# A change to a kernel

A Trainium2 kernel in raw Bass. Each change is traced through the code before it is run; then its result is given, and at the end why.

## The inputs

From the reference program:

~~~python
kernel_name = 'mk_prb_d2_jaxref_r8_1f216a'
~~~

The reference program's inputs, by name, type and shape:

~~~text
L0_attn_x: float32 [8, 512, 128]
L0_attn_Wq: float32 [128, 128]
L0_attn_Wk: float32 [128, 128]
L0_attn_Wv: float32 [128, 128]
L0_attn_Wproj: float32 [128, 128]
L0_attn_lambda_q1: float32 [4]
L0_attn_lambda_k1: float32 [4]
L0_attn_lambda_q2: float32 [4]
L0_attn_lambda_k2: float32 [4]
L0_ffn_weight: float32 [128, 128]
L0_ffn_bias: float32 [128]
L1_attn_Wq: float32 [128, 128]
L1_attn_Wk: float32 [128, 128]
L1_attn_Wv: float32 [128, 128]
L1_attn_Wo: float32 [128, 128]
L1_attn_bo: float32 [128]
L1_ffn_Wqkv: float32 [6, 128, 3072]
L1_ffn_q_scale: float32 [6, 64]
L1_ffn_k_scale: float32 [6, 64]
L1_ffn_Wo: float32 [6, 1024, 128]
L1_ffn_ln_g: float32 [6, 128]
L1_ffn_ln_b: float32 [6, 128]
L1_ffn_W1: float32 [6, 128, 682]
L1_ffn_b1: float32 [6, 682]
L1_ffn_W2: float32 [6, 341, 128]
L1_ffn_b2: float32 [6, 128]
~~~

## The kernel

This version passes the check below. Parts that the changes do not touch are left out, as marked.

~~~python
from contextlib import ExitStack
import numpy as np
import concourse.bass as bass
from concourse import mybir
F32 = mybir.dt.float32
BF16 = mybir.dt.bfloat16
ALU = mybir.AluOpType
ACT = mybir.ActivationFunctionType
AX = mybir.AxisListType
P = 128
D = 128
B = 8
T = 512
NT = T // P
SLOTS = NT + 1
NEG = -1e30
H = 16
HD = D // H
HV0 = 2 * HD
NV0 = H // 2
PAD = 32
GH = P // PAD
# ... lines 23 to 28 stand in the diff
WIN = 32
NW = P // WIN
DI = int(D * 4 * 2 / 3)
DCH = 3
DLAST = DI - 2 * P
LAMBDA_INIT = 0.8 - 0.6 * float(np.exp(-0.3 * 1))
MAGIC = 1.5 * 2.0 ** 23
PAIRS = B // 2
XO = 48
C_ID, C_SH, C_ED, C_TRI, C_WIN, C_WIN0 = 0, 128, 256, 384, 512, 576
C_ROT = C_WIN0 + 2 * WIN
C_XP = C_ROT + 2 * NT * HD
C_ALL = C_XP + 4 * NT * DH
def constants():
# ... lines 43 to 54 left out
    f = 1.0 / 10000.0 ** (np.arange(0, HD, 2) / HD)
# ... lines 56 to 59 left out
    half = np.arange(0, DH, 2)
    a = pos[:, :, None] * (1.0 / 10000.0 ** (half / DH))
    s = ((half + 0.4 * DH) / (1.4 * DH)) ** ((pos[:, :, None] - T // 2) / (WIN // 2))
# ... lines 63 to 67 left out
def program(nc, x, consts, wqkv0, wproj0, wff0, rows0, wqkv1, wo1, wqkv, wo, qkscale, w1, w2, cols, b2, out):
    with ExitStack() as outer:
        def sb(name, shape, dt=F32, ctx=outer):
            return ctx.enter_context(nc.sbuf_tensor(name, shape, dt))
        PS = outer.enter_context(nc.psum_tensor("PS", [P, 8, 512], F32))
        CT = sb("CT", [P, C_ALL])
        ident = CT[:, C_ID:C_ID + P]
        identb = sb("identb", [P, P], BF16)
        winb = sb("winb", [P, 2, 2 * WIN], BF16)
        trib = sb("trib", [P, P], BF16)
# ... lines 78 to 83 stand in the diff
        def rsqrt(link, y, v, t):
            link(nc.vector.tensor_scalar(y.bitcast(I32), v.bitcast(I32), -0.5, float(0x5F3759DF), ALU.mult, ALU.add))
            for _ in range(3):
                link(nc.vector.tensor_tensor(t, y, y, ALU.mult))
                link(nc.vector.scalar_tensor_tensor(out=t, in0=t, scalar=-0.5, in1=v, op0=ALU.mult, op1=ALU.mult))
                link(nc.vector.scalar_tensor_tensor(out=y, in0=t, scalar=1.5, in1=y, op0=ALU.add, op1=ALU.mult))
# ... lines 90 to 94 left out
        def phase(ctx):
            mine = used[:]
            used.clear()
            def clear():
                with nc.Block() as block:
                    @block.gpsimd
                    def _(pool):
                        for s in mine:
                            pool.sem_clear(s)
            ctx.callback(clear)
            return ctx.enter_context(nc.Block())
        def normalise_rows(block, src, sem, sums, sqs, loaded=None):
            s_sum, s_cen, s_sq, s_ch = sem
            mean, var, inv, tmp = (sums[:, i] for i in range(4))
            @block.vector
            def _(dve):
                n = [0]
                def link(ins):
                    n[0] += 1
                    ins.then_inc(s_ch, 1)
                    dve.wait_ge(s_ch, n[0])
                wide = lambda z: z.unsqueeze(2).to_broadcast([P, NT, D])
                for b in range(B):
                    s = src[:, b * NT:b * NT + NT, :]
                    if loaded is not None:
                        dve.wait_ge(loaded[b], 16)
                    link(dve.tensor_reduce(mean[:, b, :], s, AX.X, ALU.add))
                    link(dve.tensor_scalar(mean[:, b, :], mean[:, b, :], -1.0 / D, None, ALU.mult))
                    dve.tensor_tensor(XL[:, b, 1:SLOTS, :], s, wide(mean[:, b, :]), ALU.add).then_inc(s_cen, 1)
                    if b:
                        dve.wait_ge(s_sq, b)
                        dve.tensor_reduce(var[:, b - 1, :], sqs[:, (b - 1) % 2, :, :], AX.X, ALU.add).then_inc(s_sum, 1)
                dve.wait_ge(s_sq, B)
                link(dve.tensor_reduce(var[:, B - 1, :], sqs[:, (B - 1) % 2, :, :], AX.X, ALU.add))
                dve.wait_ge(s_sum, B - 1)
                flat = lambda z: z.rearrange("p b t -> p (b t)")
                link(dve.tensor_scalar(flat(var), flat(var), 1.0 / D, 1e-5, ALU.mult, ALU.add))
# ... lines 132 to 136 left out
            @block.scalar
            def _(act):
                for b in range(B):
                    act.wait_ge(s_cen, b + 1)
                    if b >= 2:
                        act.wait_ge(s_sum, b - 1)
                    act.activation(sqs[:, b % 2, :, :], XL[:, b, 1:SLOTS, :], ACT.Square).then_inc(s_sq, 1)
        W1q = sb("W1q", [P, 3 * D])
        WO1 = sb("WO1", [P, D])
# ... lines 146 to 152 stand in the diff
            WP0 = sb("WP0", [P, D], F32, ctx)
            WF0 = sb("WF0", [P, D], F32, ctx)
            WFT = sb("WFT", [P, D], F32, ctx)
            lam = sb("lam", [P, 8], F32, ctx)
            xs = sb("xs", [P, NT, D], F32, ctx)
            xT = sb("xT", [P, T], F32, ctx)
            rms = sb("rms", [P, 3, NT, 2 * H], F32, ctx)
            SP = sb("SP", [P, 2, NT, H, 3, HD], BF16, ctx)
            QT = sb("QT", [P, H, T], BF16, ctx)
            KT = sb("KT", [P, H, T], BF16, ctx)
            V1 = sb("V1", [P, NT, NV0, PAD], F32, ctx)
            PT = sb("PT", [P, PTN, NT * T], F32, ctx)
# ... lines 165 to 170 stand in the diff
            Y = sb("Y", [P, NT, D], F32, ctx)
            yt = sb("yt", [P, NT, GH, HV0], F32, ctx)
            rec = sb("rec", [P, 2, NT, GH], F32, ctx)
            YT = sb("YT", [P, T], F32, ctx)
            xd = sb("xd", [P, NT, D], F32, ctx)
            xdT = sb("xdT", [P, T], F32, ctx)
# ... lines 177 to 180 left out
            with ExitStack() as c2:
                def sem(name):
                    return scoped(c2, name)
# ... lines 184 to 187 left out
                block = phase(c2)
                @block.sync
                def _(sp):
                    xv = x.rearrange("b (t p) d -> p b t d", p=P)
                    for b in range(B):
                        sp.dma_start(X0[:, b * NT:b * NT + NT, :], xv[:, b]).then_inc(s_ld[b], 16)
                    for dst, src in ((CT, consts), (W0, wqkv0), (WP0, wproj0), (WF0, wff0), (ROWS, rows0), (W1q, wqkv1), (WO1, wo1)):
                        sp.dma_start(dst[:, :], src).then_inc(s_cst, 16)
                    sp.wait_ge(s_cst, 7 * 16)
                @block.gpsimd
                def _(pool):
                    pool.memset(QT[:, :, :], 0.0).then_inc(s_mem, 1)
                    pool.memset(KT[:, :, :], 0.0).then_inc(s_mem, 1)
                    pool.memset(V1[:, :, :, :], 0.0).then_inc(s_mem, 1)
                    for b in range(B):
                        pool.memset(XL[:, b, 0, :], 0.0).then_inc(s_mem, 1)
                    pool.wait_ge(s_mem, 3 + B)
                    pool.memset(V1[:, :, :, HV0:HV0 + 1], 1.0)
                normalise_rows(block, X0, names, sums, sqs, s_ld)
            with ExitStack() as c2:
                def sem(name):
                    return scoped(c2, name)
                s_lam = sem("lambda_chain")
                s_exp = sem("lambda_exp")
                block = phase(c2)
                @block.vector
                def _(dve):
                    dve.tensor_copy(identb[:, :], ident)
                    dve.tensor_copy(winb[:, :, :].rearrange("p a r -> p (a r)"), CT[:, C_WIN:C_ROT])
                    dve.tensor_copy(trib[:, :], CT[:, C_TRI:C_TRI + P])
                    dve.tensor_tensor(qa[:, 0:8], lamv[:, 0:8], lamv[:, 8:16], ALU.mult).then_inc(s_lam, 1)
                    dve.wait_ge(s_lam, 1)
                    dve.tensor_reduce(lam[:, 0:2], qa[:, 0:8].rearrange("p (a c) -> p a c", a=2), AX.X, ALU.add).then_inc(s_lam, 1)
                    dve.wait_ge(s_exp, 1)
                    dve.tensor_tensor(lam[:, 4:5], lam[:, 3:4], lam[:, 2:3], ALU.subtract).then_inc(s_lam, 1)
                    dve.wait_ge(s_lam, 3)
                    dve.tensor_scalar(lam[:, 5:6], lam[:, 4:5], -LAMBDA_INIT, None, ALU.add).then_inc(s_lam, 1)
                @block.scalar
                def _(act):
                    act.wait_ge(s_lam, 2)
                    act.activation(lam[:, 2:4], lam[:, 0:2], ACT.Exp).then_inc(s_exp, 1)
# ... lines 229 to 254 left out
            with ExitStack() as c2:
                def sem(name):
                    return scoped(c2, name)
                s_ch, s_wt = sem("wquant_chain"), sem("wquant_transposed")
                block = phase(c2)
                @block.vector
                def _(dve):
                    n = [0]
                    def link(ins):
                        n[0] += 1
                        ins.then_inc(s_ch, 1)
                        dve.wait_ge(s_ch, n[0])
                    link(fake_quant(link, WF0[:, :], WF0[:, :], 4))
                    dve.wait_ge(s_wt, 1)
                    dve.tensor_copy(WFT[:, :], PS[:, 0, 0:P])
                @block.tensor
                def _(pe):
                    pe.wait_ge(s_ch, NQ)
                    pe.transpose(PS[:, 0, 0:P], WF0[:, :], ident).then_inc(s_wt, 1)
            def attention():
                with ExitStack() as c2:
                    def sem(name):
                        return scoped(c2, "a0_" + name)
                    s_xs, s_xT, s_xTr, s_qkv = sem("xs"), sem("xT"), sem("xT_sbuf"), sem("qkv")
                    s_sq, s_spl, s_ch = sem("squares"), sem("parts"), sem("dve_chain")
                    s_qkp = sem("qk_repeated")
                    s_qt, s_qe, s_ke = sem("qk_transposed"), sem("qT_sbuf"), sem("kT_sbuf")
                    s_sc, s_ex, s_pv, s_pve = sem("scores"), sem("exps"), sem("values_summed"), sem("sums_sbuf")
                    s_yg, s_yn = sem("group_transposed"), sem("group_normal")
                    s_yt, s_ye, s_xd, s_xt, s_xe = sem("y_transposed"), sem("yT_sbuf"), sem("xd"), sem("xd_transposed"), sem("xdT_sbuf")
                    s_pr, s_bt = sem("projected"), sem("batch_done")
                    block = phase(c2)
                    hv = HV0
                    scale = float(HD) ** -0.5
                    STEPS = NG + 2
                    NC = 43
                    def keys(jt):
                        return (0, T, 2 * T, T + 3 * P)[jt], jt * P
                    @block.gpsimd
                    def _(pool):
                        pool.memset(spare[:, 0:1], 0.0).then_inc(s_xT, 1)
                        pool.memset(spare[:, 1:2], 0.0).then_inc(s_bt, 1)
                        with loop(pool, 0, B) as b:
                            pool.wait_ge(s_xT, b + 1)
                            pool.tensor_copy(xs[:, :, :], XL[:, b, 1:SLOTS, :]).then_inc(s_xs, 1)
                    @block.tensor
                    def _(pe):
                        with loop(pe, 0, B) as b:
# ... lines 303 to 335 left out
                            def values(g, jt):
# ... lines 337 to 340 left out
                                for i in range(GH):
                                    h = GH * g + i
                                    at, q0 = keys(jt)
# ... lines 344 to 378 left out
                    def _(act):
                        with loop(act, 0, B) as b:
# ... lines 381 to 384 left out
                            for i in range(H // 2):
                                act.wait_ge(s_qt, b * H + 2 * i + 1)
                                b0 = 4 * (i % 2)
                                act.activation(QT[0:KS, 2 * i:2 * i + 2, :], PS[0:KS, b0:b0 + 2, :], ACT.Copy).then_inc(s_qe, 1)
                            def sums_out(g):
                                act.wait_ge(s_pv, b * NG + g + 1)
                                if g:
                                    act.wait_ge(s_yg, b * NG + g)
                                act.activation(OT[:, :], PS[:, 6, :], ACT.Copy).then_inc(s_pve, 1)
                            for st in range(STEPS):
                                ge = st
                                if ge < NG:
                                    for k in range(GH):
                                        h = GH * ge + k
                                        if ge >= 2 and k == 0:
                                            act.wait_ge(s_pv, b * NG + ge - 1)
                                        act.wait_ge(s_sc, b * H + h + 1)
                                        n = 10 * P
                                        act.activation(PT[:, h % PTN, 0:n],
                                                       PS[:, 3 * (h % 2):3 * (h % 2) + 3, :].rearrange("p k n -> p (k n)")[:, 0:n],
                                                       ACT.Exp, scale=scale).then_inc(s_ex, 1)
# ... lines 406 to 408 left out
                            act.activation(xdT[:, :], PS[:, 1, :], ACT.Copy).then_inc(s_xe, 1)
                            act.wait_ge(s_yt, b + 1)
                            act.activation(YT[:, :], PS[:, 0, :], ACT.Copy).then_inc(s_ye, 1)
                    @block.vector
                    def _(dve):
                        with loop(dve, 0, B) as b:
                            n = [0]
                            def link(ins):
                                n[0] += 1
                                ins.then_inc(s_ch, 1)
                                dve.wait_ge(s_ch, b * NC + n[0])
                            def parts(src, rest, to):
                                for i in range(3):
                                    for k, r in enumerate(rest):
                                        ins = nc.vector.tensor_copy(to(i, k), r if i else src[k])
                                    if i < 2:
                                        link(ins)
                                        for k, r in enumerate(rest):
                                            ins = nc.vector.tensor_tensor(r, r if i else src[k], to(i, k), ALU.subtract)
                                        link(ins)
                                return ins
# ... lines 430 to 444 left out
                            half = HD // 2
# ... lines 446 to 451 left out
                            parts(both(q4), both(q4), split).then_inc(s_spl, 1)
# ... lines 453 to 460 left out
                            for i in range(H // 2):
                                dve.wait_ge(s_qt, b * H + 2 * i + 2)
                                b0 = 4 * (i % 2) + 2
                                nc.vector.tensor_copy(KT[0:KS, 2 * i:2 * i + 2, :], PS[0:KS, b0:b0 + 2, :]).then_inc(s_ke, 1)
                            fake_quant(link, XL[:, b, 1:SLOTS, :].rearrange("p t d -> p (t d)"),
                                       xd[:, :, :].rearrange("p t d -> p (t d)"), 16).then_inc(s_xd, 1)
                            def outputs(g):
                                dve.wait_ge(s_yg, b * NG + g + 1)
                                o = PS[:, 7, :].rearrange("p (t h e) -> p t h e", t=NT, h=GH)
                                den, rc = o[:, :, :, hv], rec[:, g % 2, :, :]
                                link(nc.vector.reciprocal(rc, den))
                                h0 = GH * (g % 2)
                                yo = Y[:, :, h0 * hv:(h0 + GH) * hv].rearrange("p t (h e) -> p t h e", e=hv)
                                rw = rc.unsqueeze(3).to_broadcast([P, NT, GH, hv])
                                if g >= 2:
                                    link(nc.vector.tensor_tensor(yt[:, :, :, :], o[:, :, :, 0:hv], rw, ALU.mult))
                                    ins = nc.vector.scalar_tensor_tensor(out=yo, in0=yt[:, :, :, :], scalar=nlam, in1=yo,
                                                                         op0=ALU.mult, op1=ALU.add)
                                else:
                                    ins = nc.vector.tensor_tensor(yo, o[:, :, :, 0:hv], rw, ALU.mult)
                                ins.then_inc(s_yn, 1)
# ... lines 482 to 484 left out
                            pr = qn[:, 0:2, :].rearrange("p a (t d) -> p (a t) d", d=D)
                            link(nc.vector.tensor_tensor(pr, PS[:, 2, :].rearrange("p (t d) -> p t d", d=D),
                                                         bias0.unsqueeze(1).to_broadcast([P, NT, D]), ALU.add))
                            tiles = lambda z: z[:, :, :].rearrange("p (b t) d -> p b t d", b=B)[:, b]
                            nc.vector.tensor_tensor(tiles(X1), tiles(X0), pr, ALU.add).then_inc(s_bt, 1)
                            assert n[0] == NC, n[0]
# ... lines 491 to 512 stand in the diff
                names = [sem(n) for n in ("ln1_sum", "ln1_centred", "ln1_sq", "ln1_chain")]
                s_v0 = sem("v_zeroed")
# ... lines 515 to 541 stand in the diff
                XT_, Q_, K_, V_ = range(4)
# ... lines 543 to 556 stand in the diff
                        claim(s_pe, n)
                        if item == XT_:
# ... lines 559 to 569 stand in the diff
                    for item in (XT_, Q_, K_, V_):
                        prep(0, item)
# ... lines 572 to 637 stand in the diff
                        n = NG * b + item + 1
                        act.wait_ge(s_pm, n)
# ... lines 640 to 651 stand in the diff
                                act.wait_ge(s_pv, NT * NG * (b - 1))
                            ins = act.activation(V2[:, b % 2, :, :, 0:HD], PS[:, 7, :].rearrange("p (t h e) -> p t h e", t=NT, e=HD), ACT.Copy)
                        ins.then_inc(s_pe, 1)
                    for item in (XT_, Q_, K_, V_):
                        prep(0, item)
                    for t in range(SLOTS1):
                        b, j = t // NG, t % NG
                        for k in range(TILES):
                            m, s, kt, g = later(t, k)
                            if 0 <= m < GROUPS * TILES:
# ... lines 662 to 685 stand in the diff
                    def link(ins):
# ... lines 687 to 752 stand in the diff
            QK = sb("QK", [P, 2, DH], F32, ctx)
            WA = sb("WA", [P, 2 * DI], F32, ctx)
            WB = sb("WB", [P, DCH, D], F32, ctx)
            COL = sb("COL", [P, 2 + 2 * DCH], F32, ctx)
            B2 = sb("B2", [P, D], F32, ctx)
            TC = sb("TC", [P, NT, 2, DH], F32, ctx)
# ... lines 759 to 765 left out
            R = two("ls_r", [P, 2 * INNER])
# ... lines 767 to 778 left out
            PR, PRT = Q[1][:, 0:INNER], Q[1][:, INNER:]
            Y, YT = R[1][:, 0:INNER], R[1][:, INNER:]
            def sem(name):
                return scoped(ctx, name)
# ... lines 783 to 797 left out
            s_so, s_mx, s_sub, s_ex = sem("local_scores"), sem("row_max"), sem("less_max"), sem("local_exp")
# ... lines 799 to 806 left out
            TILES = B * NT
            block = phase(ctx)
# ... lines 809 to 837 left out
            S_BANK, PT_BANK, O_BANK, O_LAST, W_BANK, X_BANK = (6, 7), (4, 5), (0, 1), (4, 5), 0, 1
            @block.sync
            def _(sp):
                with loop(sp, 0, DEPTH) as l:
                    sp.wait_ge(free_attn, l + 1)
                    sp.dma_start(WQ[:, :], wqkv[l]).then_inc(w_attn, 16)
                    for a in range(2):
                        for e in range(2):
                            sp.dma_start(WO[e * DH:e * DH + DH, a * 4:a * 4 + 4, :], wo[l][a * DH:a * DH + DH, e:H // 2:2, :]).then_inc(w_attn, 16)
                    sp.dma_start(QK[:, :, :], qkscale[l].rearrange("p (a e) -> p a e", a=2)).then_inc(w_attn, 16)
                    sp.wait_ge(free_ffn, l + 1)
                    sp.dma_start(WA[:, :], w1[l]).then_inc(w_ffn, 16)
                    sp.dma_start(WB[:, :, :], w2[l]).then_inc(w_ffn, 16)
                    sp.dma_start(COL[:, :], cols[l]).then_inc(w_ffn, 16)
                    sp.dma_start(B2[:, :], b2[l]).then_inc(w_ffn, 16)
                    def slot(front, mid, back, order):
                        if front:
# ... lines 855 to 860 left out
                            for e in range(2):
                                at = e * DH
# ... lines 863 to 873 left out
            def _(pool):
# ... lines 875 to 890 left out
                with loop(pool, 0, DEPTH) as l:
# ... lines 892 to 900 left out
                    def slot(front, mid, back, order):
                        if front:
# ... lines 903 to 905 left out
                            scale = lambda a: rn[:, q, a * H:a * H + H].unsqueeze(2).to_broadcast([P, H, DH])
# ... lines 907 to 911 left out
                            def link(ins):
                                step[0] += 1
                                ins.then_inc(s_nw, 1)
                                pool.wait_ge(s_nw, (n - 1) * NP + step[0])
# ... lines 916 to 940 left out
            def _(pe):
                def shift(s, at, b, done):
                    src = XL
# ... lines 944 to 946 left out
                with loop(pe, 0, DEPTH) as l:
# ... lines 948 to 951 left out
                    def prep(b):
                        pe.wait_ge(s_xc, 16 * (l * (B - 1) + b))
                        rows_up(xs[0])
# ... lines 955 to 959 left out
                    def slot(front, mid, back, order):
                        if front:
                            fb, ft, nf = front
                            nf = l * TILES + nf + 1
                            rows = xsT[0][:, XO - 1 + ft * P:XO - 1 + ft * P + P]
# ... lines 965 to 1018 left out
                        if back:
# ... lines 1020 to 1025 left out
                            for i in range(H // 2):
                                for e in range(2):
                                    r = slice(e * DH, e * DH + DH)
                                    o, at = (banks(O_BANK[e]), i * (DH + 1)) if i < H // 2 - 1 else (banks(O_LAST[e]), 0)
# ... lines 1030 to 1061 left out
                    def layer(p, more):
# ... lines 1063 to 1068 left out
                        for part, done, after in ((1, f_g, f_xe), (0, f_a, f_ge)):
                            for s in range(2):
# ... lines 1071 to 1073 left out
                                for c in range(DCH):
                                    k = P if c < DCH - 1 else DLAST
                                    at = part * DI + c * P
# ... lines 1077 to 1092 left out
            def _(act):
                with loop(act, 0, DEPTH) as l:
                    def prep(b):
                        act.wait_ge(s_xt, l * B + b + 1)
                        act.activation(xsT[0][0:DH, XO - 1:XO - 1 + T], banks(X_BANK)[0:DH], ACT.Copy)
                        act.activation(xsT[0][DH:P, XO:XO + T], banks(X_BANK)[DH:P], ACT.Copy).then_inc(s_xe, 1)
# ... lines 1099 to 1302 left out
            def _(dve):
                for b in range(B):
                    o = X1[:, b * NT:b * NT + NT, :]
                    dve.tensor_tensor(o, o, XL[:, b, 1:SLOTS, :], ALU.add).then_inc(s_f, 1)
            @block.sync
            def _(sp):
                ov = out.rearrange("b (t p) d -> p b t d", p=P)
                for b in range(B):
                    sp.wait_ge(s_f, b + 1)
                    sp.dma_start(ov[:, b], X1[:, b * NT:b * NT + NT, :]).then_inc(s_o, 16)
                sp.wait_ge(s_o, 16 * B)
# ... lines 1314 to 1344 left out
~~~

## The check

Each version is built for the chip and then run in the instruction-level simulator with its race detector on. The run must end, and the outputs must be finite and agree with the reference within bounds. A version can fail by a data race, a semaphore race, a deadlock, NaN or inf, wrong values, a read of memory that it has not written, or a refusal by the build. The simulator fills memory that was never written with NaN and refuses most reads of bytes that still belong to an earlier tile.

## Change 1, to the kernel above

~~~diff
--- before.py
+++ after.py
@@ -23,6 +23,8 @@
 NG = H // GH
 PTN = 2 * GH
 KS = 9 * HD
+MROW = 96
+RING = 4
 DEPTH = 6
 DH = 64
 INNER = H * DH
@@ -78,6 +80,7 @@
         spare = sb("spare", [P, 2])
         X1 = sb("X1", [P, B * NT, D])
         XL = sb("XL", [P, B, SLOTS, D])
+        scratch = nc.dram_tensor("scratch", (2, 2, 3, P, T), BF16, kind="Internal").ap()
         I32 = mybir.dt.int32
         def loop(eng, start, stop):
             return nc.Fori(start, stop, engines=bass.OrderedEngineSet([eng.engine]), hint_back_edge=True)
@@ -146,7 +149,6 @@
         ROWS = sb("ROWS", [P, 2 * D + 16])
         bias0, bias1, lamv = ROWS[:, 0:D], ROWS[:, D:2 * D], ROWS[:, 2 * D:]
         sums = sb("sums", [P, 4, B, NT])
-        sqs = sb("sqs", [P, 2, NT, D])
         with ExitStack() as ctx:
             X0 = sb("X0", [P, B * NT, D], F32, ctx)
             W0 = sb("W0", [P, 3 * D], F32, ctx)
@@ -165,6 +167,7 @@
             half = NT * T // 2
             sq, ra = (PT[:, 0, i * half:(i + 1) * half].rearrange("p (t c) -> p t c", t=NT) for i in range(2))
             qn = PT[:, 1, 0:half].rearrange("p (t c) -> p t c", t=NT)
+            sqs = PT[:, 1, half:].rearrange("p (a t d) -> p a t d", a=2, t=NT)
             PK = PT[:, 2:5, :].rearrange("p a n -> p (a n)")[:, 0:NT * H * KS].bitcast(BF16)
             PK = PK.rearrange("p (a n k) -> p a n k", a=2, k=KS)
             OT = sb("OT", [P, T], F32, ctx)
@@ -491,22 +494,23 @@
             attention()
         with ExitStack() as ctx:
             PT = sb("PT1", [P, 2, GH, NT, T], F32, ctx)
-            QT = sb("QT1", [P, 2, T], F32, ctx)
-            KZ = sb("KZ", [P, 2, NG, T], F32, ctx)
+            QT = sb("QT1", [P, RING, GH, T], BF16, ctx)
+            KT = sb("KT1", [P, RING, GH, T], BF16, ctx)
+            QP = sb("QP", [P, 3, T], BF16, ctx)
+            KP = sb("KP", [P, 3, T], BF16, ctx)
+            QR = sb("QR", [P, T], F32, ctx)
+            KR = sb("KR", [P, T], F32, ctx)
             V2 = sb("V2", [P, 2, NT, H, PAD], F32, ctx)
             xT = sb("xT1", [P, T], F32, ctx)
-            KR = sb("KR", [P, T], F32, ctx)
-            mxs = sb("mxs", [P, 2, NT, GH], F32, ctx)
+            mxs = sb("mxs", [P, 2, GH, NT], F32, ctx)
             MXS = sb("MXS", [P, 2, NT, GH, PAD], BF16, ctx)
             MXT = sb("MXT", [P, 2, T], BF16, ctx)
-            ONE = sb("ONE", [P, P], BF16, ctx)
             OT = sb("OT1", [P, T], F32, ctx)
             Y = sb("Y1", [P, NT, D], F32, ctx)
             YT = sb("YT1", [P, T], F32, ctx)
             pr = sb("pr", [P, NT, D], F32, ctx)
             rec = sb("rec1", [P, NT, GH], F32, ctx)
-            hsum = sb("hsum", [P, H], F32, ctx)
-            mk = sb("mk", [P, NG], F32, ctx)
+            sqs = PT[:, 0, 0:2, 0, :].rearrange("p a (t d) -> p a t d", d=D)
             with ExitStack() as c2:
                 def sem(name):
                     return scoped(c2, name)
@@ -515,27 +519,33 @@
                 block = phase(c2)
                 @block.gpsimd
                 def _(pool):
-                    pool.memset(MXS[:, :, :, :, :], 0.0)
-                    pool.memset(ONE[:, :], 1.0)
+                    pool.memset(MXS[:, :, :, :, :], 0.0).then_inc(s_v0, 1)
+                    pool.wait_ge(s_v0, 1)
+                    pool.memset(QT[MROW - PAD:MROW, :, :, :], 0.0).then_inc(s_v0, 1)
+                    pool.wait_ge(s_v0, 2)
+                    pool.memset(KT[MROW - PAD:MROW, :, :, :], 1.0).then_inc(s_v0, 1)
+                    pool.wait_ge(s_v0, 3)
                     pool.memset(V2[:, :, :, :, :], 0.0).then_inc(s_v0, 1)
-                    pool.wait_ge(s_v0, 1)
+                    pool.wait_ge(s_v0, 4)
                     pool.memset(V2[:, :, :, :, HD:HD + 1], 1.0)
                 normalise_rows(block, X1, names, sums, sqs)
             with ExitStack() as c2:
                 def sem(name):
                     return scoped(c2, "a1_" + name)
                 s_mp, s_mx, s_ms = sem("scores_for_max"), sem("max_taken"), sem("max_parts")
-                s_mt, s_me = sem("max_transposed"), sem("max_sbuf")
+                s_mt, s_me, s_mr = sem("max_transposed"), sem("max_sbuf"), sem("max_rows")
                 s_sc, s_ex = sem("scores"), sem("exps")
                 s_pv, s_oe, s_og, s_yn = sem("values_summed"), sem("sums_sbuf"), sem("sums_transposed"), sem("group_normal")
-                s_pm, s_pe, s_kz, s_mk = sem("prep_matmul"), sem("prep_sbuf"), sem("keys_masked"), sem("head_masks")
+                s_pm, s_pe, s_rq, s_rk = sem("prep_matmul"), sem("prep_sbuf"), sem("q_parts"), sem("k_parts")
+                s_wq, s_wk, s_pk = sem("q_written"), sem("k_written"), [sem(f"group_packed{i}") for i in range(2)]
                 s_yt, s_ye, s_wo, s_wb, s_bt = sem("y_transposed"), sem("yT_sbuf"), sem("projected"), sem("biased"), sem("batch_done")
-                s_ch = sem("dve_chain")
+                s_ch, s_pc = sem("dve_chain"), sem("pool_chain")
                 block = phase(c2)
                 GROUPS = B * NG
                 TILES = NT * GH
-                LAG = TILES + 4
-                SLOTS1 = GROUPS + 4
+                LAG = TILES + 8
+                SLOTS1 = GROUPS + 5
+                PACK = 16 * 18
                 scale = float(HD) ** -0.5
                 rows = lambda g: slice(PAD * g, PAD * g + PAD)
                 cols_ = lambda t: slice(t * P, t * P + P)
@@ -543,14 +553,54 @@
                 def later(t, k):
                     m = TILES * t + k - LAG
                     s, i = m // TILES, m % TILES
-                    return m, s, i // GH, (i + 2) % GH
-                def prepared(t):
-                    return t // NG + 1, t % NG
+                    return m, s, i // NT, i % NT
+                def prepared(t, k):
+                    b, at = t // NG + 1, (t % NG, k)
+                    items = {(0, 9): XT_, (0, 13): Q_, (1, 9): K_, (2, 9): V_}
+                    return (b, items[at]) if b < B and at in items else None
+                @block.sync
+                def _(sp):
+                    def written(b):
+                        sp.wait_ge(s_rq, 3 * (b + 1))
+                        for c in range(3):
+                            sp.dma_start(scratch[b % 2, 0, c], QP[:, c, :]).then_inc(s_wq, 16)
+                        sp.wait_ge(s_rk, 3 * (b + 1))
+                        for c in range(3):
+                            sp.dma_start(scratch[b % 2, 1, c], KP[:, c, :]).then_inc(s_wk, 16)
+                    def packed(s):
+                        b, j = s // NG, s % NG
+                        if s >= RING:
+                            sp.wait_ge(s_sc, TILES * (s - RING + 1))
+                        for op, to, done in ((0, QT, s_wq), (1, KT, s_wk)):
+                            if j == 0:
+                                sp.wait_ge(done, 48 * (b + 1))
+                            for r in range(3):
+                                for c in range(3):
+                                    at = HD * (3 * r + c)
+                                    src = scratch[b % 2, op, c if op == 0 else (r + c) % 3, j * GH * HD:(j + 1) * GH * HD]
+                                    sp.dma_start(to[at:at + HD, s % RING, :, :],
+                                                 src.rearrange("(h e) t -> e h t", e=HD)).then_inc(s_pk[s % 2], 16)
+                    def maxima(s):
+                        sp.wait_ge(s_me, s + 1)
+                        for h in range(GH):
+                            sp.dma_start(QT[KS:KS + 3, s % RING, h, :], MXT[PAD * h:PAD * h + 3, s % 2, :]).then_inc(s_mr, 16)
+                    written(0)
+                    packed(0)
+                    packed(1)
+                    for t in range(GROUPS + 1):
+                        if t:
+                            maxima(t - 1)
+                        if t % NG == 2 and t // NG + 1 < B:
+                            written(t // NG + 1)
+                        if t + 2 < GROUPS:
+                            packed(t + 2)
+                    sp.wait_ge(s_mr, 64 * GROUPS)
                 @block.tensor
                 def _(pe):
-                    held = [(s_mk, 1)]
+                    held = [None]
                     def claim(sem_, count):
-                        pe.wait_ge(*held[0])
+                        if held[0]:
+                            pe.wait_ge(*held[0])
                         held[0] = (sem_, count)
                     def prep(b, item):
                         n = NG * b + item + 1
@@ -559,11 +609,11 @@
                             for t in range(NT):
                                 ins = pe.transpose(PS[:, 7, cols_(t)], XL[:, b, 1 + t, :], ident)
                         elif item == V_:
-                            pe.wait_ge(s_pe, NG * b + XT_ + 1)
                             for t in range(NT):
                                 ins = pe.matmul(PS[:, 7, cols_(t)], xT[:, cols_(t)], W1q[:, 2 * D:3 * D], start=True, stop=True)
                         else:
-                            pe.wait_ge(s_pe, NG * b + XT_ + 1)
+                            if item == Q_:
+                                pe.wait_ge(s_pe, NG * b + XT_ + 1)
                             w = W1q[:, 0:D] if item == Q_ else W1q[:, D:2 * D]
                             ins = pe.matmul(PS[:, 7, :], w, xT[:, :], start=True, stop=True)
                         ins.then_inc(s_pm, 1)
@@ -572,66 +622,69 @@
                     for t in range(SLOTS1):
                         b, j = t // NG, t % NG
                         for k in range(TILES):
-                            if t < GROUPS:
-                                n = TILES * t + k
-                                it, g = k // GH, k % GH
+                            if t < GROUPS and k % 2 == 0:
+                                n = (TILES * t + k) // 2
+                                g, it = k // NT, k % NT
                                 if k == 0:
-                                    pe.wait_ge(s_kz, t + 1)
-                                    if j == 0:
-                                        pe.wait_ge(s_pe, NG * b + Q_ + 1)
-                                if n >= 3:
-                                    pe.wait_ge(s_mx, n - 2)
-                                pe.matmul(PS[:, n % 3, :], QT[rows(g), b % 2, cols_(it)], KZ[rows(g), b % 2, j, :],
-                                          start=True, stop=True).then_inc(s_mp, 1)
+                                    pe.wait_ge(s_pk[t % 2], PACK * (t // 2 + 1))
+                                if n >= 2:
+                                    pe.wait_ge(s_mx, n - 1)
+                                for i in range(2):
+                                    ins = pe.matmul(PS[:, 2 * (n % 2) + i, :], QT[0:KS, t % RING, g, cols_(it + i)], KT[0:KS, t % RING, g, :],
+                                                    start=True, stop=True)
+                                ins.then_inc(s_mp, 1)
                             m, s, kt, g = later(t, k)
                             if 0 <= m < GROUPS * TILES:
-                                p, js = (s // NG) % 2, s % NG
                                 if m % TILES == 0:
-                                    pe.wait_ge(s_me, s + 1)
-                                if m >= 3:
-                                    pe.wait_ge(s_ex, m - 2)
-                                pe.matmul(PS[:, 3 + m % 3, :], KZ[rows(g), p, js, cols_(kt)], QT[rows(g), p, :], start=True, stop=False)
-                                pe.matmul(PS[:, 3 + m % 3, :], ONE[rows(g), :], MXT[rows(g), s % 2, :],
-                                          start=False, stop=True).then_inc(s_sc, 1)
-                            if k == 2 and 0 <= t - 1 < GROUPS:
+                                    pe.wait_ge(s_mr, 64 * (s + 1))
+                                if m >= 2:
+                                    pe.wait_ge(s_ex, m - 1)
+                                pe.matmul(PS[:, 4 + m % 2, :], KT[0:KS + 3, s % RING, g, cols_(kt)], QT[0:KS + 3, s % RING, g, :],
+                                          start=True, stop=True).then_inc(s_sc, 1)
+                            if k == 3 and 0 <= t - 1 < GROUPS:
                                 pe.wait_ge(s_ms, t)
                                 claim(s_me, t)
                                 for i in range(NT):
                                     ins = pe.matmul(PS[:, 7, cols_(i)], MXS[:, (t - 1) % 2, i, :, :].rearrange("p h k -> p (h k)"),
                                                     identb[:, :], start=True, stop=True)
                                 ins.then_inc(s_mt, 1)
-                            if k in (4, 6, 8, 10) and 0 <= t - 2 < GROUPS:
-                                s, kt = t - 2, (k - 4) // 2
-                                p, js = (s // NG) % 2, s % NG
+                            if k in (8, 10, 12, 14) and 0 <= t - 2 < GROUPS:
+                                s, kt = t - 2, (k - 8) // 2
+                                if kt == 0:
+                                    if s % NG == 0:
+                                        pe.wait_ge(s_pe, NG * (s // NG) + V_ + 1)
+                                    if s:
+                                        pe.wait_ge(s_oe, s)
                                 pe.wait_ge(s_ex, TILES * s + GH * (kt + 1))
-                                if kt == 0 and s:
-                                    pe.wait_ge(s_oe, s)
-                                if kt == 0 and js == 0:
-                                    pe.wait_ge(s_pe, NG * (s // NG) + V_ + 1)
                                 for g in range(GH):
-                                    ins = pe.matmul(PS[rows(g), 6, :], V2[:, p, kt, GH * g + js, :], PT[:, s % 2, g, kt, :],
+                                    ins = pe.matmul(PS[rows(g), 6, :], V2[:, (s // NG) % 2, kt, GH * (s % NG) + g, :], PT[:, s % 2, g, kt, :],
                                                     start=(kt == 0), stop=(kt == NT - 1), skip_group_check=True)
                                 ins.then_inc(s_pv, 1)
-                            if k == 5 and b + 1 < B:
-                                prep(*prepared(t))
-                            if k == 9 and j == 2 and b >= 1:
+                            if k == 6 and 0 <= t - 3 < GROUPS:
+                                pe.wait_ge(s_oe, t - 2)
+                                claim(s_yn, t - 2)
+                                for i in range(NT):
+                                    ins = pe.transpose(PS[:, 7, cols_(i)], OT[:, cols_(i)], ident)
+                                ins.then_inc(s_og, 1)
+                            if prepared(t, k):
+                                prep(*prepared(t, k))
+                            if k == 13 and j == 3 and b >= 1:
                                 pe.wait_ge(s_yn, NG * b)
                                 claim(s_ye, b)
                                 for i in range(NT):
                                     ins = pe.transpose(PS[:, 7, cols_(i)], Y[:, i, :], ident)
                                 ins.then_inc(s_yt, 1)
-                            if k == 9 and j == 3 and b >= 1:
-                                pe.wait_ge(s_ye, b)
-                                claim(s_wb, b)
+                            if k == 9 and j == 3 and b >= 2:
+                                pe.wait_ge(s_ye, b - 1)
+                                claim(s_wb, b - 1)
                                 for i in range(NT):
                                     ins = pe.matmul(PS[:, 7, cols_(i)], YT[:, cols_(i)], WO1[:, :], start=True, stop=True)
                                 ins.then_inc(s_wo, 1)
-                            if k == 13 and 0 <= t - 2 < GROUPS:
-                                pe.wait_ge(s_oe, t - 1)
-                                claim(s_yn, t - 1)
-                                for i in range(NT):
-                                    ins = pe.transpose(PS[:, 7, cols_(i)], OT[:, cols_(i)], ident)
-                                ins.then_inc(s_og, 1)
+                    pe.wait_ge(s_ye, B)
+                    claim(s_wb, B)
+                    for i in range(NT):
+                        ins = pe.matmul(PS[:, 7, cols_(i)], YT[:, cols_(i)], WO1[:, :], start=True, stop=True)
+                    ins.then_inc(s_wo, 1)
                 @block.scalar
                 def _(act):
                     def prep(b, item):
@@ -640,12 +693,12 @@
                         if item == XT_:
                             ins = act.activation(xT[:, :], PS[:, 7, :], ACT.Copy)
                         elif item == Q_:
-                            if b >= 2:
-                                act.wait_ge(s_sc, TILES * NG * (b - 1))
-                            ins = act.activation(QT[:, b % 2, :], PS[:, 7, :], ACT.Copy)
+                            if b:
+                                act.wait_ge(s_rq, 3 * b)
+                            ins = act.activation(QR[:, :], PS[:, 7, :], ACT.Copy)
                         elif item == K_:
-                            if b >= 1:
-                                act.wait_ge(s_kz, NG * b)
+                            if b:
+                                act.wait_ge(s_rk, 3 * b)
                             ins = act.activation(KR[:, :], PS[:, 7, :], ACT.Copy)
                         else:
                             if b >= 2:
@@ -662,24 +715,24 @@
                                 act.wait_ge(s_sc, m + 1)
                                 if m % GH == 0 and s >= 2:
                                     act.wait_ge(s_pv, NT * (s - 2) + kt + 1)
-                                act.activation(PT[:, s % 2, g, kt, :], PS[:, 3 + m % 3, :], ACT.Exp, scale=scale).then_inc(s_ex, 1)
+                                act.activation(PT[:, s % 2, g, kt, :], PS[:, 4 + m % 2, :], ACT.Exp, scale=scale).then_inc(s_ex, 1)
+                            if k == 0 and 0 <= t - 3 < GROUPS:
+                                act.wait_ge(s_pv, NT * (t - 2))
+                                if t >= 4:
+                                    act.wait_ge(s_og, t - 3)
+                                act.activation(OT[:, :], PS[:, 6, :], ACT.Copy).then_inc(s_oe, 1)
                             if k == 3 and 0 <= t - 1 < GROUPS:
                                 act.wait_ge(s_mt, t)
                                 if t >= 3:
-                                    act.wait_ge(s_sc, TILES * (t - 2))
+                                    act.wait_ge(s_mr, 64 * (t - 2))
                                 act.activation(MXT[:, (t - 1) % 2, :], PS[:, 7, :], ACT.Copy).then_inc(s_me, 1)
-                            if k == 6 and b + 1 < B:
-                                prep(*prepared(t))
-                            if k == 10 and j == 2 and b >= 1:
+                            if prepared(t, k):
+                                prep(*prepared(t, k))
+                            if k == 13 and j == 3 and b >= 1:
                                 act.wait_ge(s_yt, b)
                                 if b >= 2:
                                     act.wait_ge(s_wo, b - 1)
                                 act.activation(YT[:, :], PS[:, 7, :], ACT.Copy).then_inc(s_ye, 1)
-                            if k == 11 and 0 <= t - 2 < GROUPS:
-                                act.wait_ge(s_pv, NT * (t - 1))
-                                if t >= 3:
-                                    act.wait_ge(s_og, t - 2)
-                                act.activation(OT[:, :], PS[:, 6, :], ACT.Copy).then_inc(s_oe, 1)
                 @block.vector
                 def _(dve):
                     n = [0]
@@ -687,66 +740,75 @@
                         n[0] += 1
                         ins.then_inc(s_ch, 1)
                         dve.wait_ge(s_ch, n[0])
-                    link(dve.tensor_reduce(hsum[:, :], ident.rearrange("p (h e) -> p h e", e=HD), AX.X, ALU.add))
-                    dve.tensor_reduce(mk[:, :], hsum[:, :].rearrange("p (g j) -> p j g", j=NG), AX.X, ALU.add).then_inc(s_mk, 1)
+                    def biased(b):
+                        dve.wait_ge(s_wo, b + 1)
+                        if b:
+                            dve.wait_ge(s_bt, b)
+                        dve.tensor_tensor(pr[:, :, :], PS[:, 7, :].rearrange("p (t d) -> p t d", d=D),
+                                          bias1.unsqueeze(1).to_broadcast([P, NT, D]), ALU.add).then_inc(s_wb, 1)
                     for t in range(SLOTS1):
                         b, j = t // NG, t % NG
-                        for k in range(TILES):
+                        for k in range(0, TILES, 2):
                             if t < GROUPS:
+                                m = (TILES * t + k) // 2
                                 if k == 0 and t >= 2:
                                     dve.wait_ge(s_ms, t - 1)
-                                dve.wait_ge(s_mp, TILES * t + k + 1)
-                                dve.tensor_reduce(mxs[:, t % 2, k // GH, k % GH:k % GH + 1], PS[:, (TILES * t + k) % 3, :],
+                                dve.wait_ge(s_mp, m + 1)
+                                dve.tensor_reduce(mxs[:, t % 2, k // NT, k % NT:k % NT + 2], PS[:, 2 * (m % 2):2 * (m % 2) + 2, :],
                                                   AX.X, ALU.max, negate=True).then_inc(s_mx, 1)
-                            if k == 11 and j == 3 and b >= 1:
-                                dve.wait_ge(s_wo, b)
-                                if b >= 2:
-                                    dve.wait_ge(s_bt, b - 1)
-                                dve.tensor_tensor(pr[:, :, :], PS[:, 7, :].rearrange("p (t d) -> p t d", d=D),
-                                                  bias1.unsqueeze(1).to_broadcast([P, NT, D]), ALU.add).then_inc(s_wb, 1)
-                            if k == 14 and 0 <= t - 2 < GROUPS:
-                                s = t - 2
+                            if k == 10 and j == 3 and b >= 2:
+                                biased(b - 2)
+                            if k == 6 and 0 <= t - 3 < GROUPS:
+                                s = t - 3
                                 dve.wait_ge(s_og, s + 1)
                                 if s % NG == 0 and s:
                                     dve.wait_ge(s_yt, s // NG)
                                 o = PS[:, 7, :].rearrange("p (t h e) -> p t h e", t=NT, h=GH)
                                 link(dve.tensor_scalar(rec[:, :, :], o[:, :, :, HD], 1e-8, None, ALU.add))
                                 link(dve.reciprocal(rec[:, :, :], rec[:, :, :]))
-                                yo = Y[:, :, :].rearrange("p t (g j e) -> p t g j e", g=GH, j=NG)[:, :, :, s % NG, :]
+                                h0 = GH * (s % NG)
+                                yo = Y[:, :, h0 * HD:(h0 + GH) * HD].rearrange("p t (h e) -> p t h e", e=HD)
                                 rw = rec[:, :, :].unsqueeze(3).to_broadcast([P, NT, GH, HD])
-                                ins = dve.tensor_tensor(yo, o[:, :, :, 0:HD], rw, ALU.mult)
-                                ins.then_inc(s_yn, 1)
+                                dve.tensor_tensor(yo, o[:, :, :, 0:HD], rw, ALU.mult).then_inc(s_yn, 1)
                                 dve.wait_ge(s_yn, s + 1)
                         if t < GROUPS:
-                            dve.wait_ge(s_mx, TILES * (t + 1))
+                            dve.wait_ge(s_mx, TILES * (t + 1) // 2)
                             if t >= 2:
                                 dve.wait_ge(s_mt, t - 1)
                             r = mxs[:, t % 2, :, :]
-                            part = lambda i: MXS[:, t % 2, :, :, i]
+                            part = lambda i: MXS[:, t % 2, :, :, i].rearrange("p t h -> p h t")
                             for i in range(2):
                                 link(dve.tensor_copy(part(i), r))
                                 link(dve.tensor_tensor(r, r, part(i), ALU.subtract))
                             dve.tensor_copy(part(2), r).then_inc(s_ms, 1)
+                    biased(B - 1)
                 @block.gpsimd
                 def _(pool):
-                    def keys(b):
-                        pool.wait_ge(s_pe, NG * b + K_ + 1)
-                        if b >= 2:
-                            pool.wait_ge(s_sc, TILES * NG * (b - 1))
-                        for j in range(NG):
-                            pool.tensor_tensor(KZ[:, b % 2, j, :], KR[:, :], mk[:, j:j + 1].to_broadcast([P, T]), ALU.mult).then_inc(s_kz, 1)
+                    n = [0]
+                    def link(ins):
+                        n[0] += 1
+                        ins.then_inc(s_pc, 1)
+                        pool.wait_ge(s_pc, n[0])
+                    def parts(b, item, rest, to, done, sent):
+                        pool.wait_ge(s_pe, NG * b + item + 1)
+                        if b:
+                            pool.wait_ge(sent, 48 * b)
+                        for i in range(3):
+                            pool.tensor_copy(to[:, i, :], rest[:, :]).then_inc(done, 1)
+                            if i < 2:
+                                pool.wait_ge(done, 3 * b + i + 1)
+                                link(pool.tensor_tensor(rest[:, :], rest[:, :], to[:, i, :], ALU.subtract))
                     def residual(b):
                         pool.wait_ge(s_wb, b + 1)
                         xb = X1[:, b * NT:b * NT + NT, :]
                         pool.tensor_tensor(xb, xb, pr[:, :, :], ALU.add).then_inc(s_bt, 1)
-                    pool.wait_ge(s_mk, 1)
-                    keys(0)
                     for b in range(B):
-                        if b + 1 < B:
-                            keys(b + 1)
-                        if b:
-                            residual(b - 1)
-                    residual(B - 1)
+                        parts(b, Q_, QR, QP, s_rq, s_wq)
+                        parts(b, K_, KR, KP, s_rk, s_wk)
+                        if b >= 3:
+                            residual(b - 3)
+                    for b in range(B - 3, B):
+                        residual(b)
         with ExitStack() as ctx:
             WQ = sb("WQ", [P, 3 * INNER], F32, ctx)
             WO = sb("WO", [P, INNER // P, D], F32, ctx)
~~~

### Trace

1. The diff, hunk by hunk.
 - Constants MROW=96 and RING=4 are added.
 - A DRAM tensor `scratch` (2,2,3,128,512) bf16 is added.
 - `sqs` loses its own buffer. It becomes a view of PT slot 1 in layer 0 and a view of PT1 in layer 1.
 - Layer 1 buffers: QT1 and KT1 become bf16 rings [P,4,4,512]. QP, KP and QR are new, mxs is reordered, and KZ, ONE, hsum and mk go.
 - Memsets chain on s_v0. QT rows 64..95 become 0 and KT rows 64..95 become 1.
 - Semaphores s_mr, s_rq, s_rk, s_wq, s_wk, s_pk[2] and s_pc are added. LAG=24, SLOTS1=37, PACK=288.
 - A sync program (`written`, `packed`, `maxima`) is added.
 - PE: max scores use banks 0..3, scores 4..5, values 6, everything else 7.
 - ACT, DVE and Pool programs are rescheduled to match.

2. Views and space. `half` = 4*512//2 = 1024, so PT[:,1,1024:2048] holds 1024 = 2*4*128 elements, and `qn` holds the other half. PT[:,0,0:2,0,:] is [P,2,512], also 2*4*128. Layer 1 buffers: PT 65536, QT+KT 32768, QP+KP 6144, QR+KR 4096, V2 16384, xT 2048, mxs 128, MXS+MXT 4096, OT/Y/YT/pr 8192, rec 64: 139456 bytes. The printed outer tensors add about 48200, giving about 183 KiB against the roughly 208 KiB that the Trainium skill's SBUF page gives as usable. Space is not the problem.

3. Are rows 72..74 ready for the 75-row matmul? KS = 72. KT rows 72..74 hold 1.0 from the memset, made in an earlier Block. QT rows 72..74 come from `QT[KS:KS + 3, s % RING, h, :]`, and PE takes `pe.wait_ge(s_mr, 64 * (s + 1))`. Rows 0..71 come from nine blocks of 8. Q part c meets K part (r+c)%3, so all nine products occur once. Each source [32,512] becomes [8,4,512], which matches the destination.

4. Pool and scratch. `parts` increments s_rq three times per batch; each subtraction follows a wait on its copy and is linked. ACT overwrites QR only after `act.wait_ge(s_rq, 3 * b)`. Pool overwrites QP only after `sent` reaches 48*b, the full total of all batches issued so far. `written(b+2)` follows s_me values that PE can cause only after its waits for batch b's packs, so the reused scratch half has been read.

5. s_mr: can maxima(s+1) add increments while the wait for maxima(s) is open? Group s's scores start at 16t+k-24 = 16s, that is slot s+1, k=8, where PE waits 64*(s+1). The transpose that leads to s_me = s+2 is in slot s+2, k=3, later on PE. So all earlier increments have arrived first, and this semaphore closes.

6. s_pk in a middle trip. Each pack makes 2*9 = 18 DMAs, 288 increments. PE waits `pe.wait_ge(s_pk[t % 2], PACK * (t // 2 + 1))` at k=0 of slot t. Packs t and t+2 share one semaphore. At sync trip t=5, maxima(4) waits s_me>=5. That needs s_mt=5, which PE issues at k=3 of slot 5, after its k=0 wait for pack 5. Pack 7 is therefore issued only after pack 5 has arrived in full. Two semaphores suffice for t>=1.

7. s_pk in the first trip. Sync runs `written(0)`, `packed(0)`, `packed(1)`, then t=0. `if t:` skips maxima, 0%4==2 is false, and `if t + 2 < GROUPS:` calls packed(2). There s=2 skips `if s >= RING:`, and j=2 skips `if j == 0:`. So what separates pack 0 from pack 2 on s_pk[0]? Nothing: neither pack 1 nor pack 2 waits for any pack to land. The 18 DMAs of pack 0 and the 18 of pack 2 can all be outstanding, 576 increments in total, while PE waits for 288.

8. Does the shared SP queue order them? The Trainium skill's DMA page says completion is not FIFO per issuing engine, and that two DMAs in flight on one semaphore can meet a wait early. Each DMA here has its own engine shares, so some of pack 2's increments may stand in for late ones of pack 0. PE would then read QT ring slot 0 with a write still outstanding. The ring slots differ (0 and 2), so the two packs' data do not collide; only the semaphore is ambiguous. The earlier loads in this kernel use a separate `s_ld[b]` per batch on the same queue, consistent with that rule.

9. Does pack 1 share the defect? It is on s_pk[1]. Pack 3 is issued at sync t=1 after maxima(0), which needs s_me=1 from PE slot 1, k=3, after PE's wait for pack 1. Only the pair 0 and 2 is exposed.

10. PSUM. Max pair n rewrites banks 2*(n%2) and +1 after s_mx>=n-1, so pair n-2 has been read. Score m rewrites bank 4+m%2 after s_ex>=m-1. Bank 6 is guarded by s_oe, and bank 7 by `claim`, which waits for the previous reader. No two engines meet in a bank.

11. Cycles. Pack t+2 waits for group t-2's scores, which finish at slot t, k=7, before PE needs pack t+2. PE issues wo at k=9 of j=3 and DVE calls biased(b-2) at k=10. residual(0) follows parts(3), whose K_ prep is at slot 9, while biased(0) is at slot 11 and biased(1) at slot 15. At t=35, wo covers b=7, and the tail covers B=8 after s_ye=8, whose last group transpose ran in slot 34. No cycle appears.

12. Ring and V2 reuse. Pack s>=4 waits s_sc for group s-4, and that group's max matmuls precede it on PE. For b>=2, ACT's V2 write waits for s_pv = 16*(b-1), which PE reaches in slot 4(b-1)+1, one slot before the V_ prep.

13. Weighing. The arithmetic, space, banks and cycles hold. The first fault met is PE's opening wait on s_pk[0]>=288, which increments of pack 2 can help meet because sync trip 0 issues packed(2) ungated. The overlap is structural, arising from program order alone, so a race check should see it whatever the timing. A data race on QT or KT slot 0 is its consequence and ranks second. The remaining doubt is whether the check treats DMAs of one queue as completing in order. The forecast is a semaphore race.

Verdict before the run: it fails with a semaphore race (chance of passing: 22 in 100).

### Result

The version failed with a semaphore race.

~~~text
SemaphoreRace: SP (I-1543) increments semaphore 165:a1_group_packed0 from 288 to 304 and is not ordered after PE (I-2359)'s wait for it >= 288, which can be met by SP (I-1506) (incremented it to 16), SP (I-1507) (incremented it to 32), SP (I-1508) (incremented it to 48), SP (I-1509) (incremented it to 64), SP (I-1510) (incremented it to 80), SP (I-1511) (incremented it to 96), SP (I-1512) (incremented it to 112), SP (I-1513) (incremented it to 128), SP (I-1514) (incremented it to 144), SP (I-1516) (incremented it to 160), SP (I-1517) (incremented it to 176), SP (I-1518) (incremented it to 192), SP (I-1519) (incremented it to 208), SP (I-1520) (incremented it to 224), SP (I-1521) (incremented it to 240), SP (I-1522) (incremented it to 256), SP (I-1523) (incremented it to 272), SP (I-1524) (incremented it to 288) and also by SP (I-1507) (incremented it to 32), SP (I-1508) (incremented it t
~~~

## Trying a fix

Step 7 found it: SP I-1543 (288 to 304) belongs to pack 2, while PE I-2359 waits for pack 0's 288; the message is cut. `packed` needs a landing wait. Separately, DVE in slot 7 awaits `s_yt` that PE's `claim` holds back, a cycle step 11 missed.

~~~diff
--- before.py
+++ after.py
@@ -570,4 +570,6 @@
                     def packed(s):
                         b, j = s // NG, s % NG
+                        if s >= 2:
+                            sp.wait_ge(s_pk[s % 2], PACK * (s // 2))
                         if s >= RING:
                             sp.wait_ge(s_sc, TILES * (s - RING + 1))
@@ -669,5 +671,5 @@
                             if prepared(t, k):
                                 prep(*prepared(t, k))
-                            if k == 13 and j == 3 and b >= 1:
+                            if k == 13 and j == 2 and b >= 1:
                                 pe.wait_ge(s_yn, NG * b)
                                 claim(s_ye, b)
@@ -675,5 +677,5 @@
                                     ins = pe.transpose(PS[:, 7, cols_(i)], Y[:, i, :], ident)
                                 ins.then_inc(s_yt, 1)
-                            if k == 9 and j == 3 and b >= 2:
+                            if k == 9 and j == 2 and b >= 2:
                                 pe.wait_ge(s_ye, b - 1)
                                 claim(s_wb, b - 1)
@@ -729,5 +731,5 @@
                             if prepared(t, k):
                                 prep(*prepared(t, k))
-                            if k == 13 and j == 3 and b >= 1:
+                            if k == 13 and j == 2 and b >= 1:
                                 act.wait_ge(s_yt, b)
                                 if b >= 2:
@@ -757,5 +759,5 @@
                                 dve.tensor_reduce(mxs[:, t % 2, k // NT, k % NT:k % NT + 2], PS[:, 2 * (m % 2):2 * (m % 2) + 2, :],
                                                   AX.X, ALU.max, negate=True).then_inc(s_mx, 1)
-                            if k == 10 and j == 3 and b >= 2:
+                            if k == 10 and j == 2 and b >= 2:
                                 biased(b - 2)
                             if k == 6 and 0 <= t - 3 < GROUPS:
~~~

Pack 2 now issues after pack 0's 288 increments. At slot 7, k=6, DVE awaited `s_yt` 1, but PE's k=13 `claim` needed `s_yn` 5 from DVE. Moving the Y transpose to slot 6 breaks that cycle; `s_yn` is then 4. Projection and bias move too, so ACT's `s_wo` wait is met first. The tail still covers batch 7. Bank 7 order and left-out lines remain risks, outweighed by the traced order. Chance of passing: 80 in 100.

The patched version passed the check.

The run confirms that the patched program passes; the patched version was not run on a chip. The landing wait cures the reported race. It gives up the overlap of packs 0 and 2, and from pack 3 on it repeats an order that already held. One semaphore per ring slot would also do. The cycle over `s_yt` follows from the printed lines, but no run reported it, and the four lines that move work to `j == 2` were not tested alone.

## Why change 1 failed

A DMA's increment that a `>=` wait for other DMAs does not count must be ordered after that wait or after the increments that it counts, and sharing a queue gives neither. The message reports an increment that is not ordered after PE's wait, and the Trainium skill's DMA page describes the same hazard for two DMAs in flight on one semaphore. Before the change, PE's score operands were written by ACT and Pool (`QT`, `KZ` and `MXT` count on `s_pe`, `s_kz` and `s_me`), so no DMA fed them.

A chip would be exposed too. Each side's outer dim is 8, so by that page at most 8 engines carry data, and at least 8 of each DMA's 16 increments arrive at once. For packs 0 and 2 together that is at least 2*18*8 = 288, the whole of PE's count, with no data landed. PE could read stale QT or KT bytes (not run).

The cycle found by reading has its own rule: a `claim` must not wait for a reader that itself waits for work issued after that `claim`.

The trace in hindsight. The forecast was right. Step 7 decided it, with step 8's completion rule. A false detail is in step 11: "At t=35, wo covers b=7". There b = 35//4 = 8; 7 is the count b-1, which is batch index 6.

Step 11's "No cycle appears" and step 13's statement that the cycles hold are false by the printed lines. At t=7, k=6, PE calls `claim(s_yn, t - 2)`, so its claim at k=13 waits for s_yn>=5 before the Y transposes that raise s_yt to 1. DVE, for s=4, waits for s_yt>=1 before it raises s_yn to 5. The check stopped at the semaphore race, so no run shows this cycle.

Step 13's doubt, whether the check treats DMAs of one queue as completing in order, is settled: it does not order them for this wait. The data race that step 13 ranks second was not reported.

To carry over. When DMA groups alternate over a few semaphores and the consumer waits for each group's count by itself, check the prologue by itself: before a later group is issued on the same semaphore, some wait must follow the arrival of the earlier group or the consumer's wait for it. A guard such as `if s >= RING:` does not cover reuse with a period of 2.
